# A change to a kernel

A Trainium2 kernel in Tile for eight cores. Each change is traced through the code before it is run; then its result is given, and at the end why.

## The inputs

From the reference program:

~~~python
kernel_name = 'mk_adaln_d1_jaxref_r8_7c14a1'
~~~

The reference program's inputs, by name, type and shape, before any split over the cores:

~~~text
L0_attn_x: bfloat16 [8, 512, 128]
L0_attn_A: bfloat16 [64, 64]
L0_attn_Bw: bfloat16 [64, 128]
L0_attn_Bb: bfloat16 [64]
L0_attn_Cw: bfloat16 [128, 64]
L0_attn_Cb: bfloat16 [128]
L0_attn_Dw: bfloat16 [128, 128]
L0_attn_Db: bfloat16 [128]
L0_attn_W_ih: bfloat16 [384, 128]
L0_attn_b_ih: bfloat16 [384]
L0_attn_W_hh: bfloat16 [384, 128]
L0_attn_b_hh: bfloat16 [384]
L0_attn_proj_w: bfloat16 [128, 128]
L0_attn_proj_b: bfloat16 [128]
L0_attn_gate_w: bfloat16 [2, 128]
L0_attn_gate_b: bfloat16 [2]
L0_ffn_gate_w: bfloat16 [8, 128]
L0_ffn_w1: bfloat16 [8, 128, 512]
L0_ffn_b1: bfloat16 [8, 512]
L0_ffn_w2: bfloat16 [8, 512, 128]
L0_ffn_b2: bfloat16 [8, 128]
L0_c: bfloat16 [8, 128]
L0_wmod: bfloat16 [128, 768]
~~~

## The kernel

This version passes the check below.

~~~python
from contextlib import ExitStack
from concourse import mybir
import concourse.bass as bass
from concourse.masks import make_identity
F32 = mybir.dt.float32
BF = mybir.dt.bfloat16
F16 = mybir.dt.float16
I32 = mybir.dt.int32
AF = mybir.ActivationFunctionType
ALU = mybir.AluOpType
AX = mybir.AxisListType
ET = mybir.EngineType
CORES = ("core_a", "core_b", "hbm")
T = 512
D = 128
NG = 12
WU = 48
C = 8
NJ = 32
TOL_G = 2.0 ** -3.5
TOL_S = 2.0 ** -3
def input_shard_spec():
    return {"L0_attn_x": (CORES, None, None), "L0_c": (CORES, None)}
def kernel(tc, ins, outs):
    nc = tc.nc
    out = outs[0]
    g = lambda n: ins["L0_attn_" + n]
    te, ve, se, gp, sy = nc.tensor, nc.vector, nc.scalar, nc.gpsimd, nc.sync
    with ExitStack() as ctx:
        cp = ctx.enter_context(tc.tile_pool(name="const", bufs=1))
        wk = ctx.enter_context(tc.tile_pool(name="work", bufs=2))
        pp = ctx.enter_context(tc.tile_pool(name="psum", bufs=1, space=bass.MemoryType.PSUM))
        def bank(tag, shape, dt=F32):
            return pp.tile(shape, dt, name=tag, tag=tag)
        def toks(i, off=0):
            lo = off + 256 * (i // 2) + i % 2
            return slice(lo, lo + 255, 2)
        def load(eng, name, shape, src):
            t = cp.tile(shape, BF, name=name)
            dst = t[:].rearrange("p (a b) d -> p a (b d)", b=2) if name == "x" else t[:]
            eng.dma_start(out=dst, in_=src)
            return t
        order = tc.manual_schedule(engines={ET.PE, ET.Activation, ET.DVE, ET.Pool})
        order.__enter__()
        zer = cp.tile([128, 4, 128], F16, name="zer")
        ve.memset(zer[:], 0.0)
        eps = cp.tile([128, 1], F32, name="eps")
        ve.memset(eps[:], 1e-5)
        x = load(sy, "x", [128, 4, D], ins["L0_attn_x"][0].rearrange("(a p b) d -> p a b d", p=128, b=2).rearrange("p a b d -> p a (b d)"))
        wmod = load(gp, "wmod", [128, 768], ins["L0_wmod"][:, :])
        wih = load(se, "wih", [128, 3, D], g("W_ih")[:, :].rearrange("(c p) d -> p c d", p=128))
        ccol = load(sy, "ccol", [128, 1], ins["L0_c"][0].unsqueeze(1))
        se.preload_act_table_set("natural_log_exp_and_others")
        whh = load(se, "whh", [128, 3, D], g("W_hh")[:, :].rearrange("(c p) d -> p c d", p=128))
        bih = load(sy, "bih", [1, 384], g("b_ih")[:].unsqueeze(0))
        bhh = load(sy, "bhh", [1, 384], g("b_hh")[:].unsqueeze(0))
        sBw = load(sy, "sBw", [64, D], g("Bw")[:, :])
        sA = load(sy, "sA", [64, 2, 64], g("A")[:, :].unsqueeze(1).to_broadcast([64, 2, 64]))
        bbr = load(sy, "bbr", [1, 2, 64], g("Bb")[:].unsqueeze(0).unsqueeze(0).to_broadcast([1, 2, 64]))
        idb = cp.tile([128, 128], BF, name="idb")
        make_identity(nc, idb[:])
        sDw = load(sy, "sDw", [128, D], g("Dw")[:, :])
        sPw = load(sy, "sPw", [128, D], g("proj_w")[:, :])
        sCw = load(sy, "sCw", [128, 2, 64], g("Cw")[:, :].unsqueeze(1).to_broadcast([128, 2, 64]))
        sgw = load(sy, "sgw", [2, D], g("gate_w")[:, :])
        cbr = load(sy, "cbr", [128, 1], g("Cb")[:].unsqueeze(1))
        dbr = load(sy, "dbr", [128, 1], g("Db")[:].unsqueeze(1))
        pbr = load(sy, "pbr", [128, 1], g("proj_b")[:].unsqueeze(1))
        gbr = load(sy, "gbr", [1, 2], g("gate_b")[:].unsqueeze(0))
        fgw = load(sy, "fgw", [8, D], ins["L0_ffn_gate_w"][:, :])
        b1r = load(sy, "b1r", [32, D], ins["L0_ffn_b1"][:, :].rearrange("e (c p) -> (e c) p", p=128))
        b2r = load(sy, "b2r", [8, D], ins["L0_ffn_b2"][:, :])
        w2 = load(sy, "w2", [128, 32, D], ins["L0_ffn_w2"][:, :, :].rearrange("e (c p) h -> p (e c) h", p=128))
        w1 = load(sy, "w1", [128, 8, 512], ins["L0_ffn_w1"][:, :, :].rearrange("e h f -> h e f"))
        ones = cp.tile([1, D], BF, name="ones")
        gp.memset(ones[:], 1.0)
        half = cp.tile([1, 1], BF, name="half")
        gp.memset(half[:], 0.5)
        idh = cp.tile([128, 128], F16, name="idh")
        gp.tensor_copy(idh[:], idb[:])
        atb = cp.tile([128, 128], BF, name="atb")
        gp.memset(atb[:], 0.0)
        bxp = cp.tile([128, WU + 256], F16, name="bxp")
        G = [cp.tile([128, T + 2], F16, name=f"G{i}") for i in range(2)]
        for t_ in G:
            gp.memset(t_[:, 0:2], 0.0)
        GL = G[(NG - 1) % 2]
        INJ = cp.tile([128, 4, 4, 128], F16, name="INJ")
        nw = cp.tile([128, 192], F16, name="nw")
        idf = cp.tile([128, 128], F32, name="idf")
        w8 = cp.tile([128, 8], F32, name="w8")
        oneb = cp.tile([128, 1], BF, name="oneb")
        nid = nw[:, 64:192]
        gp.memset(nw[:], 0.0)
        gp.tensor_scalar(nid, idh[:], -1.0, None, ALU.mult)
        gp.tensor_copy(idf[:], idb[:])
        gp.memset(oneb[:], 1.0)
        zt = [[cp.tile([128, 130], F16, name=f"z{j}_{q}") for q in range(2)] for j in range(4)]
        hT = cp.tile([128, T], F16, name="hT")
        wihT = cp.tile([128, 3, D], BF, name="wihT")
        whhT = cp.tile([128, 3, D], BF, name="whhT")
        bwT = cp.tile([128, 64], BF, name="bwT")
        oW = cp.tile([128, 3, D], F16, name="oW")
        cwT, dwT, pwT = oW[:, 0, :], oW[:, 1, :], oW[:, 2, :]
        gwT = cp.tile([128, 2], BF, name="gwT")
        fb_ = cp.tile([128, 40], F32, name="fb_")
        fgT, b1T = fb_[:, 0:8], fb_[:, 8:40]
        modc = cp.tile([128, 6], F32, name="modc")
        bcol = cp.tile([128, 7], F32, name="bcol")
        gcol = cp.tile([128, 2], F32, name="gcol")
        sgn = cp.tile([128, 2], F32, name="sgn")
        dg = cp.tile([128, 2, D], F16, name="dg")
        gbB = cp.tile([128, D], F32, name="gbB")
        on = cp.tile([128, 128], F16, name="on")
        gp.memset(on[:], 1.0)
        gx = cp.tile([128, 4, 2], F32, name="gx")
        ybr = cp.tile([1, 2, D], F16, name="ybr")
        w2g = cp.tile([128, 32, D], BF, name="w2g")
        b2g = cp.tile([8, D], F16, name="b2g")
        S = cp.tile([128, 256], F16, name="S")
        Sw = cp.tile([128, NJ], F16, name="Sw")
        Shi = cp.tile([128, 256], BF, name="Shi")
        Slo = cp.tile([128, 256], BF, name="Slo")
        st = cp.tile([128, 4, 6], F32, name="st")
        mv = cp.tile([128, 4, 2], F32, name="mv")
        sd = cp.tile([128, 4], F32, name="sd")
        rs = cp.tile([128, 4], F32, name="rs")
        xn = cp.tile([128, 4, D], F16, name="xn")
        csb = cp.tile([128, 1], F16, name="csb")
        cc_ = cp.tile([128, 3], F32, name="cc_")
        def keep_clock(n, tag="X3"):
            warm = bank(tag, [128, 512])
            for _ in range(n):
                te.matmul(warm[:], zer[:, 0, :], zer[:].rearrange("p a b -> p (a b)"), start=True, stop=True)
        keep_clock(6)
        wtp = bank("ZA", [128, 3, D], BF)
        for k in range(3):
            te.transpose(wtp[:, k, :], wih[:, k, :], idb[:])
        keep_clock(1)
        wtq = bank("s0", [128, 3, D], BF)
        for k in range(3):
            te.transpose(wtq[:, k, :], whh[:, k, :], idb[:])
        keep_clock(1)
        for i in range(4):
            ve.bn_stats(st[:, i, :], x[:, i, :])
        ve.tensor_scalar(cc_[:, 0:1], ccol[:], -80.0, None, ALU.max)
        for i in range(4):
            ve.bn_aggr(mv[:, i, :], st[:, i, :])
        se.activation(cc_[:, 1:2], cc_[:, 0:1], AF.Exp, scale=-1.0)
        se.activation(sd[:], mv[:, :, 1], AF.Ln, bias=eps[:])
        ve.tensor_copy(wihT[:, 0:2, :], wtp[:, 0:2, :])
        ve.tensor_scalar(cc_[:, 1:2], cc_[:, 1:2], 1.0, None, ALU.add)
        ve.tensor_copy(wihT[:, 2, :], wtp[:, 2, :])
        ve.reciprocal(cc_[:, 2:3], cc_[:, 1:2])
        ve.tensor_scalar(csb[:], ccol[:], cc_[:, 2:3], None, ALU.mult)
        se.activation(rs[:], sd[:], AF.Exp, scale=-0.5)
        se.preload_act_table_set("silu_and_others")
        mcp = bank("X0", [128, 16])
        for k, j in enumerate((1, 4, 0, 3, 2, 5)):
            te.matmul(mcp[:, k:k + 1], wmod[:, j * D:(j + 1) * D], csb[:, 0:1], start=True, stop=True)
        xtp = [bank(z_, [128, 256], F16) for z_ in ("ZB", "ZA")]
        for i in (3, 0, 1, 2):
            (gp if i == 3 else ve).tensor_scalar(xn[:, i, :], x[:, i, :], mv[:, i, 0:1], rs[:, i:i + 1], ALU.subtract, ALU.mult)
        for i in (0, 1, 2, 3):
            te.transpose(xtp[i // 2][:, i % 2 * D:(i % 2 + 1) * D], xn[:, i, :], idh[:])
        ve.tensor_scalar(modc[:, 0:2], mcp[:, 0:2], 1.0, None, ALU.add)
        ve.tensor_copy(modc[:, 2:6], mcp[:, 2:6])
        for j in range(4):
            for q in range(2):
                gp.memset(zt[j][q][:, 0:2], 0.0)
        for e in range(8):
            gp.memset(w8[:, e:e + 1], float(8 - e))
        mcq = bank("X1", [128, 16])
        one_, hf_ = ones[:, 0:1], half[:, 0:1]
        col = lambda row, q: row[:, q * D:(q + 1) * D]
        for k, (rows, wt) in enumerate((
                ((col(bih, 0), col(bhh, 0)), one_), ((col(bih, 1), col(bhh, 1)), one_), ((col(bih, 2),), one_),
                ((col(bhh, 2),), hf_), ((bbr[:].rearrange("o a b -> o (a b)"),), one_),
                ((col(bih, 0), col(bhh, 0)), hf_), ((col(bih, 1), col(bhh, 1)), hf_))):
            for m, row in enumerate(rows):
                te.matmul(mcq[:, k:k + 1], row, wt, start=m == 0, stop=m == len(rows) - 1)
        stp = bank("s1", [128, 128], BF)
        te.transpose(stp[:, 64:128], sBw[:], idb[0:64, 0:64])
        te.transpose(stp[:, 0:64], sA[:].rearrange("m a k -> m (a k)"), idb[0:64, 0:64])
        keep_clock(1)
        ile = lambda ap: ap.rearrange("d (q p) -> d p q", q=2)
        two = lambda ap: ap.rearrange("d (p q) -> d p q", q=2)
        ve.tensor_scalar(two(hT[:, 0:256]), ile(xtp[0][:]), modc[:, 0:1], modc[:, 2:3], ALU.mult, ALU.add)
        se.activation(two(hT[:, 256:512]), ile(xtp[1][:]), AF.Identity, bias=modc[:, 2:3], scale=modc[:, 0:1])
        se.copy(whhT[:, 0:2, :], wtq[:, 0:2, :])
        se.copy(bcol[:], mcq[:, 0:7])
        ve.tensor_copy(bwT[:], stp[:, 64:128])
        ve.tensor_copy(atb[0:64, 0:64], stp[0:64, 0:64])
        ve.tensor_copy(atb[64:128, 64:128], stp[64:128, 0:64])
        ve.tensor_scalar(whhT[:, 2, :], wtq[:, 2, :], 0.5, None, ALU.mult)
        for j in range(3):
            gp.tensor_copy(INJ[:, j, 0, :], bcol[:, 3:4].to_broadcast([128, 128]))
        state = [None]
        step_no = [-WU]
        live = {}
        last = []
        def ssm_pe():
            s = step_no[0]
            if s >= C:
                return
            if "ssm" not in live:
                live["ssm"] = bank("s1", [128, 2, NJ])
            p = live["ssm"][:, s % 2, :]
            i0 = WU + s
            te.matmul(p, idh[:], bxp[:, i0:i0 + 8 * (NJ - 1) + 1:8], start=True, stop=state[0] is None)
            if state[0] is not None:
                te.matmul(p, atb[:], state[0], start=False, stop=True)
            live["p"] = p
        def ssm_act():
            s = step_no[0]
            if s >= C:
                return
            step_no[0] += 1
            if s >= 0:
                o = S[:, s:s + 8 * (NJ - 1) + 1:8]
            elif s == -1:
                o = Sw[:]
            else:
                o = wk.tile([128, NJ], F16, name="ss")[:]
            last.append(se.activation(o, live["p"], AF.Silu))
            state[0] = o
        first = cp.tile([128, 2, 4, 128], F16, name="first")
        X = {}
        Z = [bank(z_, [128, 4, 128]) for z_ in ("ZA", "ZB")]
        U = {}
        NU = 4 * NG
        def unit(u):
            if u not in U:
                j = u % 4
                U[u] = {q: wk.tile([128, 128], F16, name=f"{q}{j}")[:] for q in ("tr", "tz", "zc", "pm", "nn")}
                U[u]["z"] = zt[j][(u // 4) % 2]
                if u < 4:
                    U[u]["tr"], U[u]["tz"] = first[:, 0, u, :], first[:, 1, u, :]
            return U[u]
        def zr(u, q):
            return Z[(u + 1 + q) % 2][:, 2 * ((u % 4) // 2) + q, :]
        def pe_inj(u):
            if 4 <= u < NU:
                if u % 4 not in X:
                    X[u % 4] = bank(f"X{u % 4}", [128, 2, 128])
                te.matmul(X[u % 4][:], idh[:], INJ[:, u % 4, 0:2, :], start=True, stop=False, skip_group_check=True)
        def keep_warm(u, n):
            for _ in range(n):
                te.matmul(X[u % 4][:], zer[:, 0, :], zer[:, 0:2, :], start=False, stop=False, skip_group_check=True)
        def pe_w(u):
            if 4 <= u < NU:
                k, j = u // 4, u % 4
                hp = G[(k - 1) % 2][:, 128 * j + 1:128 * j + 129]
                te.matmul(X[j][:, 1, :], whhT[:, 0, :], hp, start=False, stop=False, skip_group_check=True)
                te.matmul(X[j][:, 0, :], whhT[:, 2, :], hp, start=False, stop=True, skip_group_check=True)
        def pe_wz(u):
            if 4 <= u < NU:
                k, j = u // 4, u % 4
                hp = G[(k - 1) % 2][:, 128 * j + 1:128 * j + 129]
                te.matmul(zr(u, 0), idh[:], INJ[:, j, 2, :], start=True, stop=False, skip_group_check=True)
                te.matmul(zr(u, 0), whhT[:, 1, :], hp, start=False, stop=True, skip_group_check=True)
        def act_r(u):
            if 4 <= u < NU:
                j, t_ = u % 4, unit(u)
                se.activation(t_["tr"], X[j][:, 1, :], AF.Tanh, scale=0.5)
        def act_z(u):
            if 4 <= u < NU:
                j, t_ = u % 4, unit(u)
                se.activation(t_["tz"], zr(u, 0), AF.Tanh, scale=0.5)
        def pool_zc(u):
            if 0 <= u < NU:
                gp.tensor_scalar(unit(u)["zc"], unit(u)["tz"], -0.5, 0.5, ALU.mult, ALU.add)
        def pool_zz(u):
            if 0 <= u < NU:
                gp.tensor_scalar(unit(u)["z"][:, 2:130], unit(u)["tz"], 0.5, 0.5, ALU.mult, ALU.add)
        def dve_pm(u):
            if 4 <= u < NU:
                j, t_ = u % 4, unit(u)
                ve.scalar_tensor_tensor(t_["pm"], t_["tr"], 1.0, X[j][:, 0, :], ALU.add, ALU.mult)
            elif u < 4:
                ve.tensor_scalar(unit(u)["pm"], unit(u)["tr"], 1.0, bcol[:, 3:4], ALU.add, ALU.mult)
        def pe_injn(u):
            if 0 <= u < NU:
                te.matmul(zr(u, 1), idh[:], INJ[:, u % 4, 3, :], start=True, stop=False, skip_group_check=True)
        def pe_pm(u):
            if 0 <= u < NU:
                te.matmul(zr(u, 1), idh[:], unit(u)["pm"], start=False, stop=True, skip_group_check=True)
        def act_n(u):
            if 0 <= u < NU:
                last.append(se.activation(unit(u)["nn"], zr(u, 1), AF.Tanh))
        def dve_b(u):
            if 0 <= u:
                t_, lo = unit(u), 128 * (u % 4)
                ve.tensor_tensor(G[(u // 4) % 2][:, lo + 2:lo + 130], t_["zc"], t_["nn"], ALU.mult)
        def dve_scan(u):
            if 0 <= u:
                g_ = G[(u // 4) % 2][:, 128 * (u % 4) + 1:128 * (u % 4) + 130]
                ve.tensor_tensor_scan(g_, unit(u)["z"][:, 1:130], g_, 0.0, ALU.mult, ALU.add)
        flag = cp.tile([1, 1], I32, name="flag")
        def okays():
            gp.tensor_scalar(okb[:], okt[:], 1.0, None, ALU.is_le)
        def decide():
            tot = live["row"] = bank("X1", [128, 2 * D])
            for q in range(3):
                live["tot"] = te.matmul(tot[0:1, 0:1], okb[:, q:q + 1], oneb[:], start=q == 0, stop=q == 2)
            last.append(se.copy(flag[:], tot[0:1, 0:1]))
        def gate_row():
            tot = live["row"]
            te.matmul(tot[:, D:], on[:], dg[:, 1, :], start=True, stop=True)
            se.copy(gbB[:], tot[:, D:])
        extra = {}
        def later(n, f):
            extra.setdefault(n, []).append(f)
        gt = cp.tile([128, 4, 2], F32, name="gt")
        def prep(n):
            if n == 5:
                ve.tensor_scalar(dg[:, 0, :], idh[:], gcol[:, 0:1], None, ALU.mult)
            elif n == 6:
                ve.tensor_scalar(dg[:, 1, :], idh[:], gcol[:, 1:2], None, ALU.mult)
            elif n in (8, 10, 12):
                q = (n - 8) // 2
                if q == 0:
                    live["tw"] = bank("s0", [128, 512])
                w = (sCw[:].rearrange("f a s -> f (a s)"), sDw[:], sPw[:])[q]
                te.matmul(live["tw"][:, q * D:(q + 1) * D], w, dg[:, 0, :], start=True, stop=True)
            elif n == 14:
                tw = live["tw"]
                te.matmul(tw[:, 384:386], sgw[:], idb[0:2, 0:2], start=True, stop=True)
                te.matmul(tw[:, 386:394], fgw[:], idb[0:8, 0:8], start=True, stop=True)
                te.matmul(tw[:, 394:426], b1r[:], idb[0:32, 0:32], start=True, stop=True)
            elif n == 15:
                ve.tensor_copy(gwT[:], live["tw"][:, 384:386])
            elif n in (16, 17, 18):
                q = n - 16
                se.copy(oW[:, q, :], live["tw"][:, q * D:(q + 1) * D])
            elif n == 19:
                ve.tensor_copy(fb_[:], live["tw"][:, 386:426])
            elif n == 21:
                p = live["gp"] = bank("s0", [128, 512])
                gl = p[:, 0:8].rearrange("p (i k) -> p i k", i=4)
                te.matmul(gl, ones[:], gbr[:].unsqueeze(1).to_broadcast([1, 4, 2]), start=True, stop=False, skip_group_check=True)
                for i in range(4):
                    te.matmul(gl[:, i, :], hT[:, toks(i)], gwT[:], start=False, stop=True, skip_group_check=True)
            elif n == 22:
                p = live["gp"]
                te.matmul(p[0:1, 128:256], cbr[:], dg[:, 0, :], start=True, stop=False, skip_group_check=True)
                te.matmul(p[0:1, 128:256], dbr[:], dg[:, 0, :], start=False, stop=True, skip_group_check=True)
                te.matmul(p[0:1, 256:384], pbr[:], dg[:, 0, :], start=True, stop=True, skip_group_check=True)
            elif n == 24:
                se.activation(gt[:], live["gp"][:, 0:8].rearrange("p (i k) -> p i k", i=4), AF.Tanh, scale=0.5)
            elif n == 25:
                ve.tensor_scalar(gx[:], gt[:], 0.5, 0.5, ALU.mult, ALU.add)
                se.copy(ybr[:], live["gp"][0:1, 128:384].rearrange("p (a d) -> p a d", a=2))
            elif 29 <= n < 34:
                y0_part(n - 29)
        def after(later_, earlier):
            for e_ in earlier:
                tc.add_manual_dep(later_.ins, e_.ins.name, mybir.DependencyInfo(
                    mybir.DependencyClass.NoSync, mybir.DependencyReason.DATA), reason="table order")
        okt = cp.tile([128, 3], F32, name="okt")
        okb = cp.tile([128, 3], BF, name="okb")
        junk = cp.tile([128, 256], F16, name="junk")
        def seams():
            dsp = bank("s1", [128, NJ])
            te.matmul(dsp[:], idh[:], Sw[:], start=True, stop=False, skip_group_check=True)
            te.matmul(dsp[:, 1:NJ], nid, S[:, 7:8 * (NJ - 1):8], start=False, stop=False, skip_group_check=True)
            te.matmul(dsp[:, 0:1], nw[:, 0:128], S[:, 255:256], start=False, stop=True, skip_group_check=True)
            se.activation(junk[:, 0:NJ], dsp[:], AF.Square, scale=1.0 / TOL_S, accum_out=okt[:, 2:3])
        def change(h):
            a_, b_ = G[(NG - 2) % 2], G[(NG - 1) % 2]
            p = live.setdefault("chg", None) or bank("X0", [128, T])
            live["chg"] = p
            sl = slice(2 + 256 * h, 258 + 256 * h)
            te.matmul(p[:, 256 * h:256 * h + 256], idh[:], a_[:, sl], start=True, stop=False, skip_group_check=True)
            te.matmul(p[:, 256 * h:256 * h + 256], nid, b_[:, sl], start=False, stop=True, skip_group_check=True)
        def measure(h):
            se.activation(junk[:], live["chg"][:, 256 * h:256 * h + 256], AF.Square, scale=1.0 / TOL_G, accum_out=okt[:, h:h + 1])
        x1 = cp.tile([128, 4, D], F32, name="x1")
        t1s = cp.tile([128, 4, D], F32, name="t1s")
        def y0_part(k):
            if k == 0:
                live["y"] = bank("s0", [128, 4, D])
                te.matmul(live["y"][:], ones[:], ybr[:, 0:1, :].to_broadcast([1, 4, D]), start=True, stop=False, skip_group_check=True)
            else:
                te.matmul(live["y"][:, k - 1, :], hT[:, toks(k - 1)], dwT, start=False, stop=False, skip_group_check=True)
        def y1_half(hf, parts):
            rows = slice(64 * hf, 64 * hf + 64)
            for q in range(2):
                for p_ in parts:
                    te.matmul(live["y"][:, 2 * hf + q, :], p_[rows, q:256:2], oW[rows, 0, :], start=False, stop=p_ is parts[-1], skip_group_check=True)
        def y1_scale(i):
            ys = wk.tile([128, D], F32, name="ys")
            se.mul(ys[:], live["y"][:, i, :], gx[:, i, 0:1])
            live["t1s"] = gp.tensor_tensor(t1s[:, i, :], ys[:], x[:, i, :], ALU.add)
        def idle(n):
            if "idle" not in live:
                live["idle"] = bank("X2", [128, T])
            for _ in range(n):
                te.matmul(live["idle"][:], zer[:, 0, :], zer[:].rearrange("p a b -> p (a b)"), start=True, stop=True)
        def y2_bias():
            y2 = bank("s1", [128, 4, D])
            b = te.matmul(y2[:], ones[:], ybr[:, 1:2, :].to_broadcast([1, 4, D]), start=True, stop=False, skip_group_check=True)
            return y2
        def sp():
            if "sp" not in live and step_no[0] < C:
                live["sp"] = True
                ssm_pe()
        def sa():
            if live.pop("sp", None):
                ssm_act()
        gin = {k: bank(b_, [128, 2, 256]) for k, b_ in enumerate(("X2", "X3", "X0"))}
        def gate_in(k, h):
            te.matmul(gin[k][:, h, :], wihT[:, k, :], hT[:, 256 * h:256 * h + 256], start=True, stop=True)
        def first_gate(q, h):
            se.activation(first[:, q, 2 * h:2 * h + 2, :], gin[q][:, h, :].rearrange("p (s t) -> p s t", s=2),
                          AF.Tanh, scale=0.5, bias=bcol[:, 5 + q:6 + q])
        def inj_n(h):
            ve.tensor_scalar(INJ[:, 2 * h:2 * h + 2, 3, :], gin[2][:, h, :].rearrange("p (s t) -> p s t", s=2),
                             bcol[:, 2:3], None, ALU.add)
        def inj_rz(q, h):
            se.activation(INJ[:, 2 * h:2 * h + 2, 1 + q, :], gin[q][:, h, :].rearrange("p (s t) -> p s t", s=2),
                          AF.Identity, bias=bcol[:, q:q + 1])
        bp = bank("s0", [128, WU + 256])
        gate_in(0, 0)
        gate_in(2, 0)
        gate_in(1, 0)
        first_gate(0, 0)
        inj_n(0)
        first_gate(1, 0)
        keep_clock(1, "s1")
        gate_in(0, 1)
        gate_in(2, 1)
        pe_injn(0)
        pe_injn(1)
        dve_pm(0)
        dve_pm(1)
        pe_pm(0)
        pe_pm(1)
        gate_in(1, 1)
        ve.tensor_scalar(unit(0)["zc"], unit(0)["tz"], -0.5, 0.5, ALU.mult, ALU.add)
        inj_n(1)
        pool_zz(0)
        pool_zc(1)
        pool_zz(1)
        mg = modc[:, 4:6]
        gp.tensor_scalar(sgn[:], mg, 0.0, 2.0, ALU.is_ge, ALU.mult)
        gp.tensor_scalar(sgn[:], sgn[:], -1.0, None, ALU.add)
        gp.tensor_tensor(gcol[:], mg, sgn[:], ALU.mult)
        gp.tensor_scalar(gcol[:], gcol[:], 0.25, None, ALU.max)
        gp.tensor_tensor(gcol[:], gcol[:], sgn[:], ALU.mult)
        gp.tensor_copy(INJ[:, 3, 0, :], bcol[:, 3:4].to_broadcast([128, 128]))
        te.matmul(bp[:], bbr[:].rearrange("o a b -> o (a b)"), one_.to_broadcast([1, WU + 256]), start=True, stop=False, skip_group_check=True)
        te.matmul(bp[0:64, WU:], bwT[:], hT[:, 0:256], start=False, stop=True, skip_group_check=True)
        te.matmul(bp[64:128, :], bwT[:], hT[:, 256 - WU:512], start=False, stop=True, skip_group_check=True)
        te.matmul(bp[0:64, 0:WU], zer[:, 0, 0:64], zer[:, 0, 0:WU], start=True, stop=True, skip_group_check=True)
        keep_clock(1, "s1")
        first_gate(0, 1)
        act_n(0)
        act_n(1)
        first_gate(1, 1)
        inj_rz(0, 0)
        slot = [(act_r, 3), (pe_wz, 3), (pe_injn, 2), (dve_b, 0), (dve_pm, 2), (pool_zz, 2), (pe_pm, 2), (pe_inj, 4),
                (dve_scan, 0), (pool_zc, 2), (act_z, 3), (act_n, 2), (pe_w, 4)]
        steps_at = {0: [sp], 4: [sa], 10: [sp], 14: [sa], 21: [sp], 25: [sa], 31: [sp], 35: [sa]}
        for n in range(NU):
            if n < 4:
                two_ = n % 3 == 2
                if two_:
                    sp()
                    sa()
                if n != 1:
                    act_r(n + 3)
                    pe_wz(n + 3)
                if n > 1:
                    pe_injn(n + 2)
                if not two_ and n > 1:
                    sp()
                dve_b(n)
                if n <= 1:
                    pe_injn(n + 2)
                if n == 2:
                    dve_scan(n)
                dve_pm(n + 2)
                if not two_:
                    sa()
                pe_pm(n + 2)
                if n == 1:
                    act_r(4)
                    act_n(3)
                    se.copy(bxp[:], bp[:])
                    pe_wz(4)
                if n >= 2:
                    pe_inj(n + 4)
                prep(n)
                if n != 2:
                    dve_scan(n)
                pool_zc(n + 2)
                act_z(n + 3)
                pool_zz(n + 2)
                if two_:
                    sp()
                    sa()
                if n != 1:
                    act_n(n + 2)
                if n == 0:
                    inj_rz(1, 0)
                if n == 1:
                    inj_rz(0, 1)
                if n == 2:
                    inj_rz(1, 1)
                if n < 2:
                    pe_inj(n + 4)
                if 0 < n < 4:
                    keep_warm(n + 4, 1)
                pe_w(n + 4)
            else:
                for q, (f, ahead) in enumerate(slot + [(None, 0)]):
                    for h in steps_at.get(n % 3 * (len(slot) + 1) + q, ()):
                        h()
                    if f:
                        f(n + ahead)
                    if f is pe_inj:
                        prep(n)
            if n == NU - 7:
                change(0)
            if step_no[0] == C and "sp" not in live:
                step_no[0] += 1
                seams()
            if n == NU - 5:
                change(1)
                measure(0)
            if n == NU - 4:
                y1_half(0, [S])
                measure(1)
                y1_scale(0)
            if n == NU - 3:
                okays()
                y1_scale(1)
                decide()
                y1_half(1, [S])
                y1_scale(2)
                y1_scale(3)
                y2 = y2_bias()
                gate_row()
                idle(1)
        assert step_no[0] > C
        order.__exit__(None, None, None)
        xn2 = cp.tile([128, 4, D], F32, name="xn2")
        h2f = cp.tile([128, T], F32, name="h2f")
        h2b = cp.tile([128, T], BF, name="h2b")
        selw = cp.tile([128, 4, 8], F32, name="selw")
        sel16 = cp.tile([128, 4, 8], F16, name="sel16")
        acc = cp.tile([128, 4, D], F32, name="acc")
        mine = cp.tile([128, 4, D], BF, name="mine")
        every = [cp.tile([128, 8, 256], BF, name=f"every{q}") for q in range(2)]
        s2 = cp.tile([128, 4, 6], F32, name="s2")
        m2 = cp.tile([128, 4, 2], F32, name="m2")
        d2 = cp.tile([128, 4], F32, name="d2")
        r2 = cp.tile([128, 4], F32, name="r2")
        rot = [0]
        def ubank(shape, dt=F32):
            rot[0] += 1
            return bank(("X0", "X1", "X2", "s0", "s1", "X3")[rot[0] % 6], shape, dt)
        def fuse():
            mark = se.copy(junk[0:1, 0:1], GL[0:1, T + 1:T + 2])
            table = se.preload_act_table_set("natural_log_exp_and_others")
            after(table, [mark])
            for i in range(4):
                te.matmul(y2[:, i, :], GL[:, toks(i, 2)], pwT, start=False, stop=True, skip_group_check=True)
            warm = bank("X3", [128, T])
            for _ in range(6):
                te.matmul(warm[:], zer[:, 0, :], zer[:].rearrange("p a b -> p (a b)"), start=True, stop=True)
            return table
        h2p = []
        def skip(i):
            ve.scalar_tensor_tensor(x1[:, i, :], y2[:, i, :], gx[:, i, 1:2], t1s[:, i, :], ALU.mult, ALU.add)
        def stats(hf, table):
            hh = slice(2 * hf, 2 * hf + 2)
            for i in (2 * hf, 2 * hf + 1):
                ve.bn_stats(s2[:, i, :], x1[:, i, :])
            for i in (2 * hf, 2 * hf + 1):
                ve.bn_aggr(m2[:, i, :], s2[:, i, :])
            ln = se.activation(d2[:, hh], m2[:, hh, 1], AF.Ln, bias=eps[:])
            after(ln, [table])
            se.activation(r2[:, hh], d2[:, hh], AF.Exp, scale=-0.5)
        def normed(hf):
            h2p.append(bank(("ZA", "ZB")[hf], [128, 256]))
            for q in range(2):
                i = 2 * hf + q
                ve.tensor_scalar(xn2[:, i, :], x1[:, i, :], m2[:, i, 0:1], r2[:, i:i + 1], ALU.subtract, ALU.mult)
                te.transpose(h2p[hf][:, q * D:(q + 1) * D], xn2[:, i, :], idf[:])
            modulate(hf, h2b)
        def modulate(hf, dst):
            se.activation(dst[:, hf * 256:hf * 256 + 256], h2p[hf][:], AF.Identity, bias=modc[:, 3:4], scale=modc[:, 1:2])
        def gating():
            t8 = lambda nm: cp.tile([128, 4, 8], F32, name=nm)
            t1_ = lambda nm: cp.tile([128, 4], F32, name=nm)
            bc = lambda v: v[:].unsqueeze(2).to_broadcast([128, 4, 8])
            lp = ubank([128, 4, 8])
            for i in range(4):
                te.matmul(lp[:, i, :], h2f[:, i * D:(i + 1) * D], fgT, start=True, stop=True)
            mx, sm, ew, em = (t1_(q) for q in ("mx", "sm", "ew", "em"))
            dl, ex, eq, oh = (t8(q) for q in ("dl", "ex", "eq", "oh"))
            ve.tensor_reduce(mx[:], lp[:], AX.X, ALU.max)
            ve.tensor_tensor(dl[:], lp[:], bc(mx), ALU.subtract)
            se.activation(ex[:], dl[:], AF.Exp)
            ve.scalar_tensor_tensor(eq[:], dl[:], 0.0, w8[:].unsqueeze(1).to_broadcast([128, 4, 8]), ALU.is_ge, ALU.mult)
            ve.tensor_reduce(em[:], eq[:], AX.X, ALU.max)
            ve.tensor_tensor(oh[:], eq[:], bc(em), ALU.is_equal)
            ve.tensor_reduce(sm[:], ex[:], AX.X, ALU.add)
            ve.reciprocal(ew[:], sm[:])
            ve.tensor_tensor(selw[:], oh[:], bc(ew), ALU.mult)
            ve.tensor_copy(sel16[:], selw[:])
        swT = cp.tile([8, T], F16, name="swT")
        def bias_2():
            swp = ubank([8, T], F16)
            for i in range(4):
                te.transpose(swp[:, i * D:(i + 1) * D], sel16[:, i, :], idh[:])
            se.copy(swT[:], swp[:])
        def bias_2b():
            b2p = ubank([128, 4, D])
            for i in range(4):
                te.matmul(b2p[:, i, :], swT[:, i * D:(i + 1) * D], b2g[:], start=True, stop=True)
            ve.tensor_tensor(acc[:], b2p[:], acc[:], ALU.add)
        def up(e, i0, ni, on_dve):
            hid = wk.tile([128, 4, D * ni], BF, name=f"hid{ni}", bufs=2)
            for c in range(4):
                u = ubank([128, D * ni])
                te.matmul(u[:], w1[:, e, c * D:(c + 1) * D], h2b[:, i0 * D:(i0 + ni) * D], start=True, stop=True)
                col = b1T[:, 4 * e + c:4 * e + c + 1]
                if c in on_dve:
                    ve.tensor_scalar(hid[:, c, :], u[:], col, 0.0, ALU.add, ALU.max)
                else:
                    se.activation(hid[:, c, :], u[:], AF.Relu, bias=col)
            return e, i0, ni, hid
        flip = [0]
        def down(e, i0, ni, hid):
            flip[0] ^= 1
            o = bank(("ZA", "ZB")[flip[0]], [128, ni, D])
            for q in range(ni):
                for c in range(4):
                    te.matmul(o[:, q, :], hid[:, c, q * D:(q + 1) * D], w2g[:, 4 * e + c, :], start=c == 0, stop=c == 3)
            return e, i0, ni, o
        def add(e, i0, ni, o):
            dst = mine if e == 7 else acc
            src = x1 if e == 0 else acc
            for q in range(ni):
                i = i0 + q
                ve.scalar_tensor_tensor(dst[:, i, :], o[:, q, :], selw[:, i, e:e + 1], src[:, i, :], ALU.mult, ALU.add)
        def send(hf):
            with tc.collective(replica_groups=[list(range(8))], shared_outs=[every[hf][:]], sems=1) as cc:
                (recv,) = cc.sems
                cc.remote_dma_broadcast_einops(every[hf][:], mine[:, 2 * hf:2 * hf + 2, :].rearrange("p n d -> p (n d)"),
                                               remote_sem=recv, repeat="R p f -> S p R f")
                cc.wait_inc(recv, 16, acquire=[every[hf][:]])
            sy.dma_start(out=out[:, hf * 256:hf * 256 + 256, :].rearrange("r (p n) d -> p r (n d)", p=128),
                         in_=every[hf][:])
        fr = nc.values_load(flag[0:1, 0:1], min_val=0, max_val=384)
        with tc.If(fr < 384):
            fb = cp
            bxf = fb.tile([64, T], F32, name="bxf")
            pb = bank("s0", [64, T])
            te.matmul(pb[:], bwT[:], hT[:], start=True, stop=True)
            ve.tensor_scalar(bxf[:], pb[:], bcol[0:64, 4:5], None, ALU.add)
            atf = fb.tile([64, 64], F32, name="atf")
            ve.tensor_copy(atf[:], atb[0:64, 0:64])
            wf = fb.tile([128, 3, D], F32, name="wf")
            ve.tensor_copy(wf[:], whhT[:])
            IC = fb.tile([128, 4, T], F16, name="IC")
            for q in range(4):
                ve.tensor_copy(IC[:, q, :].rearrange("p (s t) -> p s t", s=4), INJ[:, :, q, :])
            hs = fb.tile([64, 1], F32, name="hs")
            ve.memset(hs[:], 0.0)
            hr = fb.tile([128, 1], F32, name="hr")
            ve.memset(hr[:], 0.0)
            Sf = fb.tile([64, T], F32, name="Sf")
            with tc.For_i(0, T) as t:
                at = bass.ds(t, 1)
                cin = fb.tile([128, 4], F32, name="cin")
                ve.tensor_copy(cin[:], IC[:, :, at].rearrange("p a o -> p (a o)"))
                bx1 = fb.tile([64, 1], F32, name="bx1")
                ve.tensor_copy(bx1[:], bxf[:, at])
                pu = bank("X1", [64, 1])
                te.matmul(pu[:], atf[:], hs[:], start=True, stop=True)
                pg = bank("ZA", [128, 4])
                for k in range(3):
                    te.matmul(pg[:, k:k + 1], wf[:, k, :], hr[:], start=True, stop=True)
                se.activation(hs[:], pu[:], AF.Silu, bias=bx1[:])
                ve.tensor_copy(Sf[:, at], hs[:])
                pre = fb.tile([128, 3], F32, name="pre")
                ve.tensor_tensor(pre[:, 0:1], pg[:, 0:1], cin[:, 1:2], ALU.add)
                ve.tensor_tensor(pre[:, 1:2], pg[:, 1:2], cin[:, 2:3], ALU.add)
                ve.tensor_tensor(pre[:, 2:3], pg[:, 2:3], cin[:, 0:1], ALU.add)
                tg = fb.tile([128, 2], F32, name="tg")
                se.activation(tg[:], pre[:, 0:2], AF.Tanh, scale=0.5)
                nv = fb.tile([128, 1], F32, name="nv")
                ve.scalar_tensor_tensor(nv[:], tg[:, 0:1], 1.0, pre[:, 2:3], ALU.add, ALU.mult)
                nt = fb.tile([128, 1], F32, name="nt")
                se.activation(nt[:], nv[:], AF.Tanh, bias=cin[:, 3:4])
                zz = fb.tile([128, 1], F32, name="zz")
                ve.tensor_scalar(zz[:], tg[:, 1:2], 0.5, 0.5, ALU.mult, ALU.add)
                df = fb.tile([128, 1], F32, name="df")
                ve.tensor_tensor(df[:], hr[:], nt[:], ALU.subtract)
                ve.scalar_tensor_tensor(hr[:], df[:], zz[:], nt[:], ALU.mult, ALU.add)
                ve.tensor_copy(GL[:, bass.ds(t + 2, 1)], hr[:])
            fhi = fb.tile([64, T], BF, name="fhi")
            ve.tensor_copy(fhi[:], Sf[:])
            flo = fb.tile([64, T], BF, name="flo")
            ve.tensor_tensor(flo[:], Sf[:], fhi[:], ALU.subtract)
            for o, i_ in ((Shi, fhi), (Slo, flo)):
                ve.tensor_copy(o[0:64, :], i_[:, 0:256])
                sy.dma_start(out=o[64:128, :], in_=i_[:, 256:512])
            for k in range(5):
                y0_part(k)
            for i in range(4):
                if i % 2 == 0:
                    y1_half(i // 2, [Shi, Slo])
                y1_scale(i)
        order = tc.manual_schedule(engines={ET.PE, ET.Activation, ET.DVE, ET.Pool})
        order.__enter__()
        table = fuse()
        skip(0)
        skip(1)
        stats(0, table)
        skip(2)
        skip(3)
        normed(0)
        stats(1, table)
        for e in range(8):
            after(gp.tensor_tensor(w2g[:, 4 * e:4 * e + 4, :], w2[:, 4 * e:4 * e + 4, :],
                                   gbB[:].unsqueeze(1).to_broadcast([128, 4, D]), ALU.mult), [live["t1s"]])
        gp.tensor_tensor(b2g[:], b2r[:], gbB[0:8, :], ALU.mult)
        steps = [(0, 0, 2, (1,)), (0, 2, 2, (1,))] + [(e, 0, 4, (2,)) for e in range(1, 6)] + [
            (6, 0, 2, (2,)), (7, 0, 2, (1, 3)), (6, 2, 2, (2,)), (7, 2, 2, (1, 3))]
        hids, outs_ = [], []
        for k, st_ in enumerate(steps):
            hids.append(up(*st_))
            if k == 0:
                normed(1)
                for hf in range(2):
                    modulate(hf, h2f)
                gating()
            if k >= 1:
                outs_.append(down(*hids[k - 1]))
                if k == 2:
                    bias_2()
                if k == 3:
                    bias_2b()
                add(*outs_[k - 1])
                if steps[k - 1][:2] == (7, 0):
                    order.__exit__(None, None, None)
                    send(0)
                    order = tc.manual_schedule(engines={ET.PE, ET.Activation, ET.DVE, ET.Pool})
                    order.__enter__()
        add(*down(*hids[-1]))
        order.__exit__(None, None, None)
        send(1)
~~~

## The check

Each version is built for the chip and then run in the instruction-level simulator with its race detector on. The run must end, and the outputs must be finite and agree with the reference within bounds. A version can fail by a data race, a semaphore race, a deadlock, NaN or inf, wrong values, a read of memory that it has not written, or a refusal by the build. The simulator fills memory that was never written with NaN and refuses most reads of bytes that still belong to an earlier tile. Tile gives a tile its slot at its first write; tiles of one tag take their slots in the order in which the code first writes them, while other ready work may be reordered; a deadlock over slots is found when the kernel is built.

## Change 1, to the kernel above

~~~diff
--- before.py
+++ after.py
@@ -528,21 +528,19 @@
                 seams()
             if n == NU - 5:
                 change(1)
-                measure(0)
             if n == NU - 4:
                 y1_half(0, [S])
+                y2 = y2_bias()
+                measure(0)
                 measure(1)
-                y1_scale(0)
             if n == NU - 3:
                 okays()
+                decide()
+                y1_scale(0)
                 y1_scale(1)
-                decide()
                 y1_half(1, [S])
                 y1_scale(2)
                 y1_scale(3)
-                y2 = y2_bias()
-                gate_row()
-                idle(1)
         assert step_no[0] > C
         order.__exit__(None, None, None)
         xn2 = cp.tile([128, 4, D], F32, name="xn2")
@@ -567,6 +565,7 @@
             after(table, [mark])
             for i in range(4):
                 te.matmul(y2[:, i, :], GL[:, toks(i, 2)], pwT, start=False, stop=True, skip_group_check=True)
+            gate_row()
             warm = bank("X3", [128, T])
             for _ in range(6):
                 te.matmul(warm[:], zer[:, 0, :], zer[:].rearrange("p a b -> p (a b)"), start=True, stop=True)
~~~

### Trace

1. The diff, hunk by hunk.
   - At `n == NU - 5` (43), `measure(0)` goes. It reads the X0 tile `chg` and writes `okt[:, 0:1]`.
   - At 44, `y2 = y2_bias()` (tag s1) and `measure(0)` come in; `y1_scale(0)` (s0 into `t1s`) goes.
   - At 45, `decide()` (tag X1, `flag`) precedes `y1_scale(0)` and `y1_scale(1)`. `y2_bias()`, `gate_row()` and `idle(1)` (tag X2) go.
   - `fuse()` gains `gate_row()` after the four y2 matmuls. It writes the X1 tile `live["row"]`, then `gbB`.

2. `measure` moves. Is `okt` complete before it is read? `measure(0)` and `measure(1)` run at 44 and `seams()` writes column 2. `okays()` at 45 reads all three columns later in the code, a dependency that Tile tracks. `change(0)` at `NU - 7` = 41 and `change(1)` at 43 fill X0 beforehand. `junk` is rewritten by one engine under tracked hazards. This closes at `okays()`.

3. The earlier `y2_bias()` takes s1 at 44. Are the ssm and `dsp` tiles of s1 finished by then? 56 steps run from -48 to 8.
   - For n = 2 and 3, three steps end. With 14 positions per n, the `sa` keys 4, 14, 25, 35 give one step at n%3 = 0, two at 1 and one at 2.
   - At n = 4, key 14 finds nothing pending, since n = 3 never ran key 10, so one step ends; n = 5 gives one, total 5.
   - n = 6 to 41 is 12 triples, 48 steps, total 53. n = 42 gives one and n = 43 gives two: 56.

   So `step_no[0] == C` at 43 with "sp" popped, and `seams()` writes and reads `dsp` at 43. `y2` comes one trip later, so the s1 order is ssm, `dsp`, `y2`.

4. Does `y2` meet another s1 tile before `fuse()` uses it? The fallback block names `bank("s0", ...)`, `bank("X1", ...)`, `bank("ZA", ...)` and s0 again in `y0_part(0)`. None is s1, so `y2` may stay live across the `tc.If`.

5. `y1_scale(0)` at 45. `y1_half(0, [S])` at 44 wrote `live["y"][:, 0:2, :]`; `y1_scale(0)` reads row 0 afterwards and writes `t1s[:, 0, :]` before `skip(0)`. `gx` dates from prep 25. Order is tracked, and this closes there.

6. `decide()` at 45 first writes X1. Its predecessor is `X[1]`, whose last unit is 45: `pe_inj(45)` at n = 41, `act_r(45)` at 42, `dve_pm(45)` at 43. All are earlier, so the new tile gets the slot. The copy to `flag` reads `tot[0:1, 0:1]`, which the three `okb` matmuls wrote.

7. `gate_row()` now runs inside `fuse()`, after the `tc.If` block. Its lines are `tot = live["row"]` and `te.matmul(tot[:, D:], on[:], dg[:, 1, :], ...)`, followed by `se.copy(gbB[:], tot[:, D:])`. What happens to X1 between `decide()` and this? The pool `pp` has `bufs=1`, so X1 has one slot. The fallback does `pu = bank("X1", [64, 1])` and `te.matmul(pu[:], atf[:], hs[:], ...)` in its loop. That block is built whether or not the runtime flag enters it.

8. Slot trace for X1. `row` takes the slot at `decide()`. Its accessors are the `decide()` matmuls, the `flag` copy, and now the `gate_row()` matmul and copy. The release depends on all accessors, so it falls after the last, which stands after the `tc.If`. `pu` is first written inside the `tc.If` and needs that release. The block is scheduled as one unit, with no interleaving with outside instructions, and `fuse()` is in a manual schedule entered only after it. So `pu` waits for the release of `row`, the release waits for `gate_row()`, and `gate_row()` waits behind the block holding `pu`. Could the reordering of ready work lift `gate_row()` ahead? Its place on PE is fixed by the second `manual_schedule`, behind the y2 matmuls, which read `GL`, which the fallback writes. The cycle stands.

9. Does another bank free it? Before the change, `gate_row()` stood at 45, so `row` was finished before the block. No other X1 slot exists.

10. Remaining places. Without `idle(1)`, X2 simply passes from `X[2]` to the later `ubank` use. `gbB` is written in `fuse()` before the Pool products `w2g` and `b2g`, so they read written data. The ACT copy after the table preload is safe: the Trainium skill's ScalarE page puts copy in every set as filler. None of these is a fault.

11. Weighing: the sole fault is the X1 tile kept live across a block that needs the same single slot. It is independent of run-time timing and would be met while the kernel is built, before any value is computed. The forecast is a slot deadlock reported by the build.

Verdict before the run: it deadlocks (chance of passing: 4 in 100).

### Result

The version deadlocked.

~~~text
concourse.bass_interp.DeadlockException: Deadlock detected!
Tile X1_1652 (needed by I-1617, BassTileConditionalBlock from kernel.py::658) is waiting for a slot of tag 'X1' (without tag= or offset=, a tile's tag is its name) of pool 'psum' (bufs=1); all of that tag's slots are held by X1_1565.
If the tiles on a line above must be live at the same time, raise bufs= for their tag or give some of them another tag.
Core 0, ins I-1712, InstTensorCopy from kernel.py::563 deadlocked waiting for instruction I-1675, InstTensorCopy from kernel.py::704 to complete in instruction I-1712
Core 0, ins I-1713, InstLoadActFuncSet from kernel.py::564 deadlocked waiting for instruction I-1712, InstTensorCopy from kernel.py::563 to start in instruction I-1713
Core 0, ins I-1714, InstMatmult from kernel.py::567 deadlocked waiting for instruction I-1675, InstTensorCopy from kernel.py::704 to complete in instruction I-1714
Core 0, ins I-1715, InstMatmult from kernel.py::567 deadlocked waiting for instruction I-1675, InstTensorCopy from kernel.py::704 to complete in instruction I-1715
Core 0, ins I-1715, InstMatmult from kernel.py::567 deadlocked waiting for instruction I-1714, InstMatmult from kernel.py::567 to start in instruction I-1715
Core 0, ins I-1716, InstMatmult from kernel.py::567 deadlocked waiting for instruction I-1715, InstMatmult from kernel.py::567 to start in instruction I-1716
Core 0, ins I-1717, InstMatmult from kernel.py::567 deadlocked waiting for instructio
~~~

## Trying a fix

Step 8 found it: X1_1565 is `row`, still held for `gate_row()`, while X1_1652 is `pu`, needed by block I-1617; `pool 'psum'` has `bufs=1`. The list is cut. `gate_row()` needs no value from `decide()`, so a fresh X1 tile after the block suffices.

~~~diff
--- before.py
+++ after.py
@@ -306,5 +306,5 @@
             last.append(se.copy(flag[:], tot[0:1, 0:1]))
         def gate_row():
-            tot = live["row"]
+            tot = bank("X1", [128, 2 * D])
             te.matmul(tot[:, D:], on[:], dg[:, 1, :], start=True, stop=True)
             se.copy(gbB[:], tot[:, D:])
~~~

`row` now ends with the `flag` copy, so `pu` can take X1; the gate tile follows `pu` and is copied to `gbB` before the X1 tile of `ubank`. Only columns written by its own matmul are read. The new risk is a later slot wait or an ordering fault that the deadlock hid, chiefly around the early `y2` or the copy after the table load. The traced s1 order and the Copy filler make both unlikely. Chance of passing: 91 in 100.

The patched version passed the check.

The run confirms that a fresh X1 tile in `gate_row()` closes the deadlock and that nothing behind it fails the check; the patched version was not run on a chip. The patch cures the fault and keeps every move of the change. `live["row"]` is now stored but never read. Another place to mend, not tried here, is `pu` in the fallback, on a tag free by then, such as X2.

## Why change 1 failed

The rule is that a tag's slot is reused only after every access to its holder. It comes from Tile's release step, which depends on all accessors, and the message bears it out. In the kernel that passed before the change, `gate_row()` ran at n = 45, so the row tile's last access came before the block, and the block found the slot free.

On a chip. The build stops while the instructions are being ordered, so no program exists and nothing reaches a chip.

The trace in hindsight. Step 8 decided it, after step 7 had found `pu` on the same tag; both hold. Recounts agree: NU is 48, so NU - 7, NU - 5, NU - 4 and NU - 3 are 41, 43, 44 and 45. The ssm steps are 3 by n = 3, 5 by n = 5, 53 by n = 41, then 54 and 56. Step 8's fixed PE order rests on `manual_schedule`, whose definition is not printed; the message shows the second and third y2 matmuls each waiting for the one before it to start, which agrees, but it is cut before the matmul of `gate_row()`. The patched version bears out step 4: `y2` stays live on s1 across the block there without a deadlock.

To carry over. When a move puts the last use of a tile after a conditional block, check whether the block writes a tile of the same single-slot tag: if that last use also has to wait for the block, the release and the block wait on each other.
